# A change to a kernel

A Trainium2 kernel in Tile for eight cores. Each change is traced through the code before it is run; then its result is given, and at the end why.

## The inputs

From the reference program:

~~~python
kernel_name = 'mk_xattn_ffn_d1_seqx_r4_77a25b'
~~~

The reference program's inputs, by name, type and shape, before any split over the cores:

~~~text
x: bfloat16 [4, 1024, 256]
ctx_1024: bfloat16 [4, 154, 256]
L0_xattn_ln_m_g: bfloat16 [256]
L0_xattn_ln_m_b: bfloat16 [256]
L0_xattn_ln_l_g: bfloat16 [256]
L0_xattn_ln_l_b: bfloat16 [256]
L0_xattn_Wq: bfloat16 [256, 1024]
L0_xattn_Wkv: bfloat16 [256, 2048]
L0_xattn_Wout: bfloat16 [1024, 256]
L0_ffn_Wg: bfloat16 [256, 8]
L0_ffn_bg: bfloat16 [8]
L0_ffn_W1: bfloat16 [8, 256, 1024]
L0_ffn_b1: bfloat16 [8, 1024]
L0_ffn_W2: bfloat16 [8, 1024, 256]
L0_ffn_b2: bfloat16 [8, 256]
~~~

## The kernel

This version passes the check below.

~~~python
from contextlib import ExitStack
from concourse import mybir, bass
from concourse.replica_groups import get_cc_xor_peer_info
F32 = mybir.dt.float32
BF = mybir.dt.bfloat16
I32 = mybir.dt.int32
AF = mybir.ActivationFunctionType
ALU = mybir.AluOpType
AX = mybir.AxisListType
R_MAX, R_MIN = 1e25, 1e-30
def input_shard_spec():
    return {
        "x": (("core_a", "core_b"), None, None),
        "ctx_1024": (("core_a", "core_b"), None, None),
    }
def exact(tc, ins, xown, gbf, idn, wg, bgr, pri, w1, w2, b1f, fin):
    nc = tc.nc
    x, ctx = ins["x"], ins["ctx_1024"]
    EPS = 1e-5
    KS = [128] * 9 + [26]
    with (
        tc.sbuf_pool(name="ec", bufs=1) as cp,
        tc.sbuf_pool(name="ew", bufs=1) as wp,
        tc.psum_pool(name="es", bufs=1) as ps,
        tc.psum_pool(name="eg", bufs=2) as pg,
    ):
        src = cp.tile([128, 10, 256], BF, name="src")
        nc.vector.memset(src[:, 9, :], 0.0)
        nc.sync.dma_start(out=src[:, 0:8, :], in_=x[0].rearrange("(t p) d -> p t d", p=128))
        nc.sync.dma_start(out=src[:, 8, :], in_=ctx[0, 0:128, :])
        nc.sync.dma_start(out=src[0:26, 9, :], in_=ctx[0, 128:154, :])
        wq = cp.tile([128, 2, 1024], BF, name="wq")
        nc.sync.dma_start(out=wq[:], in_=ins["L0_xattn_Wq"].rearrange("(k p) n -> p k n", p=128))
        wkv = cp.tile([128, 2, 2048], BF, name="wkv")
        nc.sync.dma_start(out=wkv[:], in_=ins["L0_xattn_Wkv"].rearrange("(k p) n -> p k n", p=128))
        wo = cp.tile([128, 8, 256], BF, name="wo")
        nc.sync.dma_start(out=wo[:], in_=ins["L0_xattn_Wout"].rearrange("(j p) n -> p j n", p=128))
        b2 = cp.tile([8, 256], BF, name="b2")
        nc.sync.dma_start(out=b2[:], in_=ins["L0_ffn_b2"][:, :])
        def norms(n, get, dst, a, b, nm):
            mv = cp.tile([128, n, 2], F32, name=nm + "v")
            r = cp.tile([128, n], F32, name=nm + "r")
            for t in range(n):
                st = wp.tile([128, 6], F32, name="st")
                nc.vector.bn_stats(out=st[:], in_=get(t))
                nc.vector.bn_aggr(out=mv[:, t, :], in_=st[:])
            nc.gpsimd.tensor_scalar(out=r[:], in0=mv[:, :, 1], scalar1=a, scalar2=b, op0=ALU.mult, op1=ALU.add)
            nc.scalar.activation(r[:], r[:], AF.Sqrt)
            nc.vector.reciprocal(r[:], r[:])
            for t in range(n):
                nc.gpsimd.tensor_scalar(out=dst[:, t, :], in0=get(t), scalar1=mv[:, t, 0:1], scalar2=r[:, t:t + 1], op0=ALU.subtract, op1=ALU.mult)
        latT = cp.tile([128, 2, 1280], BF, name="latT")
        ownT = cp.tile([128, 2, 512], BF, name="ownT")
        xh = cp.tile([128, 12, 256], BF, name="xh")
        ch = cp.tile([128, 2, 256], BF, name="ch")
        norms(12, lambda t: src[:, t, :] if t < 8 else xown[:, t - 8, :], xh, 1.0 + EPS, EPS * EPS, "nx")
        norms(2, lambda t: src[:, 8 + t, :], ch, 1.0, EPS, "nc")
        for t in range(14):
            hat = xh[:, t, :] if t < 12 else ch[:, t - 12, :]
            dst, c0 = (ownT, (t - 8) * 128) if 8 <= t < 12 else (latT, (t if t < 8 else t - 4) * 128)
            g = pg.tile([128, 2, 128], BF, name="g")
            gi = 0 if t < 12 else 2
            for k in range(2):
                nc.tensor.transpose(g[:, k, :], hat[:, k * 128:(k + 1) * 128], idn[:])
                nc.scalar.activation(dst[:, k, c0:c0 + 128], g[:, k, :], AF.Identity, bias=gbf[:, gi + 1, k:k + 1], scale=gbf[:, gi, k:k + 1])
        OT = cp.tile([128, 8, 512], BF, name="OT")
        for j in range(8):
            KT = wp.tile([128, 1178], BF, name="KT")
            QT = wp.tile([128, 512], BF, name="QT")
            V = wp.tile([128, 10, 128], BF, name="V")
            for c0, n in ((0, 512), (512, 512), (1024, 154)):
                g = pg.tile([128, 512], F32, name="g")
                for k in range(2):
                    nc.tensor.matmul(g[:, 0:n], wkv[:, k, j * 128:(j + 1) * 128], latT[:, k, c0:c0 + n], start=(k == 0), stop=(k == 1))
                nc.scalar.copy(KT[:, c0:c0 + n], g[:, 0:n])
            g = pg.tile([128, 512], F32, name="g")
            for k in range(2):
                nc.tensor.matmul(g[:], wq[:, k, j * 128:(j + 1) * 128], ownT[:, k, :], start=(k == 0), stop=(k == 1))
            nc.scalar.copy(QT[:], g[:])
            for t0, n in ((0, 4), (4, 4), (8, 2)):
                g = pg.tile([128, 4, 128], F32, name="g")
                for t in range(n):
                    for k in range(2):
                        nc.tensor.matmul(g[:, t, :], latT[:, k, (t0 + t) * 128:(t0 + t + 1) * 128], wkv[:, k, 1024 + j * 128:1024 + (j + 1) * 128], start=(k == 0), stop=(k == 1))
                nc.scalar.copy(V[:, t0:t0 + n, :], g[:, 0:n, :])
            Or = wp.tile([128, 4, 2, 64], F32, name="Or")
            sm = wp.tile([128, 4, 2, 1], F32, name="sm")
            for i in range(2):
                hs = slice(64 * i, 64 * i + 64)
                for q in range(4):
                    S = ps.tile([128, 1178], F32, name="S")
                    for c0, n in ((0, 512), (512, 512), (1024, 154)):
                        nc.tensor.matmul(S[:, c0:c0 + n], QT[hs, q * 128:(q + 1) * 128], KT[hs, c0:c0 + n], start=True, stop=True)
                    Sb = wp.tile([128, 1178], F32, name="Sb", bufs=1)
                    nc.scalar.copy(Sb[:], S[:])
                    m = wp.tile([128, 1], F32, name="m")
                    nc.vector.reduce_max(m[:], Sb[:], axis=AX.X)
                    nc.gpsimd.tensor_scalar(out=m[:], in0=m[:], scalar1=-0.125, scalar2=None, op0=ALU.mult)
                    P = wp.tile([128, 1178], BF, name="P")
                    nc.scalar.activation(P[:], Sb[:], AF.Exp, bias=m[:], scale=0.125, accum_out=sm[:, q, i, :])
                    T = ps.tile([128, 10, 128], BF, name="T")
                    PT = wp.tile([128, 10, 128], BF, name="PT")
                    for t in range(10):
                        nc.tensor.transpose(T[0:KS[t], t, :], P[:, t * 128:t * 128 + KS[t]], idn[:])
                    nc.scalar.copy(PT[:, 0:9, :], T[:, 0:9, :])
                    nc.scalar.copy(PT[0:26, 9, :], T[0:26, 9, :])
                    O = ps.tile([128, 64], F32, name="O")
                    for t in range(10):
                        nc.tensor.matmul(O[:], PT[0:KS[t], t, :], V[0:KS[t], t, hs], start=(t == 0), stop=(t == 9))
                    nc.scalar.copy(Or[:, q, i, :], O[:])
            On = wp.tile([128, 4, 2, 64], BF, name="On")
            nc.vector.reciprocal(sm[:], sm[:])
            nc.gpsimd.tensor_tensor(On[:], Or[:], sm[:].to_broadcast([128, 4, 2, 64]), op=ALU.mult)
            g = pg.tile([128, 512], BF, name="g")
            for q in range(4):
                nc.tensor.transpose(g[:, q * 128:(q + 1) * 128], On[:, q].rearrange("p a b -> p (a b)"), idn[:])
            nc.scalar.copy(OT[:, j, :], g[:])
        x1 = cp.tile([128, 4, 256], F32, name="x1")
        def add(q, g, scale):
            y = wp.tile([128, 256], F32, name="y")
            nc.scalar.activation(y[:], g[:], AF.Copy, scale=scale)
            nc.gpsimd.tensor_tensor(x1[:, q, :], y[:], x1[:, q, :], op=ALU.add)
        nc.gpsimd.tensor_copy(x1[:], xown[:])
        for q in range(4):
            g = pg.tile([128, 256], F32, name="g")
            for j in range(8):
                nc.tensor.matmul(g[:], OT[:, j, q * 128:(q + 1) * 128], wo[:, j, :], start=(j == 0), stop=(j == 7))
            add(q, g, 1.0)
        xn = cp.tile([128, 4, 256], BF, name="xn")
        norms(4, lambda t: x1[:, t, :], xn, 1.0, EPS, "nz")
        xnT = cp.tile([128, 2, 512], BF, name="xnT")
        for k in range(2):
            g = pg.tile([128, 512], BF, name="g")
            for t in range(4):
                nc.tensor.transpose(g[:, t * 128:(t + 1) * 128], xn[:, t, k * 128:(k + 1) * 128], idn[:])
            nc.scalar.copy(xnT[:, k, :], g[:])
        ones = cp.tile([1, 128], BF, name="ones")
        nc.vector.memset(ones[:], 1.0)
        g = pg.tile([128, 4, 8], F32, name="g")
        for t in range(4):
            nc.tensor.matmul(g[:, t, :], ones[:], bgr[:], start=True, stop=False)
            for k in range(2):
                nc.tensor.matmul(g[:, t, :], xnT[:, k, t * 128:(t + 1) * 128], wg[:, k, :], start=False, stop=(k == 1))
        mx = cp.tile([128, 4, 1], F32, name="mx")
        lg = cp.tile([128, 4, 8], F32, name="lg")
        oh = cp.tile([128, 4, 8], F32, name="oh")
        ex = cp.tile([128, 4, 8], F32, name="ex")
        wt = cp.tile([128, 4, 1], F32, name="wt")
        nc.vector.reduce_max(mx[:], g[:], axis=AX.X)
        nc.vector.tensor_tensor(lg[:], g[:], mx[:].to_broadcast([128, 4, 8]), op=ALU.subtract)
        nc.scalar.activation(ex[:], lg[:], AF.Exp)
        nc.vector.reduce_sum(wt[:], ex[:], axis=AX.X)
        nc.vector.reciprocal(wt[:], wt[:])
        nc.vector.scalar_tensor_tensor(out=oh[:], in0=lg[:], scalar=0.0, in1=pri[:], op0=ALU.is_ge, op1=ALU.mult)
        nc.vector.reduce_max(mx[:], oh[:], axis=AX.X)
        nc.vector.tensor_tensor(oh[:], pri[:], mx[:].to_broadcast([128, 4, 8]), op=ALU.is_equal)
        ohb = cp.tile([128, 4, 8], BF, name="ohb")
        nc.vector.tensor_copy(ohb[:], oh[:])
        nc.vector.tensor_tensor(oh[:], oh[:], wt[:].to_broadcast([128, 4, 8]), op=ALU.mult)
        g = pg.tile([8, 512], BF, name="g")
        for t in range(4):
            nc.tensor.transpose(g[0:8, t * 128:(t + 1) * 128], ohb[:, t, :], idn[:])
        ohT = cp.tile([8, 512], BF, name="ohT")
        nc.vector.tensor_copy(ohT[:], g[:])
        for q in range(4):
            g = pg.tile([128, 256], F32, name="g")
            nc.tensor.matmul(g[:], ohT[:, q * 128:(q + 1) * 128], b2[:], start=True, stop=True)
            add(q, g, wt[:, q, :])
        for e in range(8):
            hT = wp.tile([128, 8, 512], BF, name="hT")
            for c in range(8):
                g = pg.tile([128, 512], F32, name="g")
                for k in range(2):
                    nc.tensor.matmul(g[:], w1[:, e, k, c * 128:(c + 1) * 128], xnT[:, k, :], start=(k == 0), stop=(k == 1))
                nc.scalar.activation(hT[:, c, :], g[:], AF.Silu, bias=b1f[:, e, c:c + 1])
            for q in range(4):
                g = pg.tile([128, 256], F32, name="g")
                for c in range(8):
                    nc.tensor.matmul(g[:], hT[:, c, q * 128:(q + 1) * 128], w2[:, e, c, :], start=(c == 0), stop=(c == 7))
                add(q, g, oh[:, q, e:e + 1])
        nc.gpsimd.tensor_copy(fin[:], x1[:])
def kernel(tc, ins, outs):
    nc = tc.nc
    out = outs[0][:, :, :].flatten_outer_dims()
    x, ctx = ins["x"], ins["ctx_1024"]
    with (
        tc.sbuf_pool(name="const", bufs=1) as cp,
        tc.sbuf_pool(name="work", bufs=2) as wp,
        ExitStack() as att,
    ):
        ppool = att.enter_context(tc.sbuf_pool(name="pp", bufs=4))
        ap = att.enter_context(tc.sbuf_pool(name="ap", bufs=1))
        ps = att.enter_context(tc.psum_pool(name="ps", bufs=2))
        po = att.enter_context(tc.psum_pool(name="po", bufs=1))
        pg = att.enter_context(tc.psum_pool(name="pg", bufs=2))
        def load(eng, shape, src, nm, pool=None):
            t = (pool or cp).tile(shape, BF, name=nm)
            eng.dma_start(out=t[:], in_=src)
            return t
        xs = ap.tile([128, 8, 256], BF, name="xs")
        for g in range(2):
            nc.sync.dma_start(out=xs[:, g * 4:g * 4 + 4, :], in_=x[0, g * 512:(g + 1) * 512, :].rearrange("(t p) d -> p t d", p=128))
        one = cp.tile([128, 1], F32, name="one")
        nc.vector.memset(one[:], 1.0)
        dmy = cp.tile([128, 1], F32, name="dmy")
        gb = cp.tile([128, 4, 2], BF, name="gb")
        cs = ap.tile([128, 2, 256], BF, name="cs")
        nc.scalar.dma_start(out=cs[:, 0, :], in_=ctx[0, 0:128, :])
        nc.scalar.dma_start(out=cs[0:26, 1, :], in_=ctx[0, 128:154, :])
        nc.scalar.preload_act_table_set("natural_log_exp_and_others")
        nc.scalar.activation(dmy[:], one[:], AF.Exp)
        for i, nm in enumerate(("ln_l_g", "ln_l_b", "ln_m_g", "ln_m_b")):
            eng = nc.sync if i < 2 else nc.scalar
            eng.dma_start(out=gb[:, i, :], in_=ins["L0_xattn_" + nm].rearrange("(k p) -> p k", p=128))
        pid = nc.sync.partition_id()
        own0 = nc.sync.snap((pid % 2) * 512)
        wkv = ins["L0_xattn_Wkv"].rearrange("(k p) n -> p k n", p=128)
        wk = load(nc.sync, [128, 2, 512], wkv[:, :, bass.ds(own0, 512)], "wk", ap)
        wq = load(nc.sync, [128, 2, 512], ins["L0_xattn_Wq"].rearrange("(k p) n -> p k n", p=128)[:, :, bass.ds(own0, 512)], "wq", ap)
        wv = load(nc.sync, [128, 2, 512], wkv[:, :, bass.ds(nc.sync.snap(own0 + 1024), 512)], "wv", ap)
        xown = load(nc.sync, [128, 4, 256], x[0, bass.ds(own0, 512), :].rearrange("(t p) d -> p t d", p=128), "xown")
        wo = load(nc.sync, [128, 4, 256], ins["L0_xattn_Wout"][bass.ds(own0, 512), :].rearrange("(j p) n -> p j n", p=128), "wo")
        wg = load(nc.sync, [128, 2, 8], ins["L0_ffn_Wg"].rearrange("(k p) n -> p k n", p=128), "wg")
        bgr = load(nc.sync, [1, 8], ins["L0_ffn_bg"][None, :], "bgr")
        b2 = load(nc.sync, [128, 8, 2], ins["L0_ffn_b2"].rearrange("e (c p) -> p e c", p=128), "b2")
        b1 = load(nc.sync, [128, 8, 8], ins["L0_ffn_b1"].rearrange("e (c p) -> p e c", p=128), "b1")
        b1z = cp.tile([128, 1024], BF, name="b1z")
        nc.gpsimd.memset(b1z[:], 0.0)
        nc.sync.dma_start(out=b1z[0:8, :], in_=ins["L0_ffn_b1"][:, :])
        b1f = cp.tile([128, 8, 8], F32, name="b1f")
        b2f = cp.tile([128, 8, 2], F32, name="b2f")
        w1 = cp.tile([128, 8, 2, 1024], BF, name="w1")
        w2 = cp.tile([128, 8, 8, 256], BF, name="w2")
        for e in range(8):
            nc.sync.dma_start(out=w1[:, e, :, :], in_=ins["L0_ffn_W1"][e].rearrange("(k p) n -> p k n", p=128))
            nc.sync.dma_start(out=w2[:, e, :, :], in_=ins["L0_ffn_W2"][e].rearrange("(k p) n -> p k n", p=128))
        EPS = 1e-5
        wz = cp.tile([128, 512], BF, name="wz")
        nc.vector.memset(wz[:], 0.0)
        def warm(pool, name, n, rhs=None, lhsT=None):
            z = pool.tile([128, 512], F32, name=name)
            lhsT = wz[:, 0:128] if lhsT is None else lhsT
            for _ in range(n):
                nc.tensor.matmul(z[0:lhsT.shape[1], :], lhsT, wz[:] if rhs is None else rhs, start=True, stop=True)
        warm(pg, "g", 12)
        idn = cp.tile([128, 128], BF, name="idn")
        nc.gpsimd.memset(idn[:], 0.0)
        nc.gpsimd.affine_select(out=idn[:], in_=idn[:], pattern=[[-1, 128]], compare_op=ALU.not_equal, fill=1.0, base=0, channel_multiplier=1)
        allf = cp.tile([128, 4, 8, 256], BF, name="allf")
        latT = ap.tile([128, 2, 1184], BF, name="latT")
        nc.gpsimd.memset(latT[:, :, 1178:1184], 0.0)
        V = ap.tile([128, 9, 8, 65], BF, name="V")
        Vt = ap.tile([128, 2, 2, 65], BF, name="Vt")
        mv = cp.tile([128, 10, 2], F32, name="mv")
        nc.vector.memset(mv[:, 8:10, :], 1.0)
        sd = cp.tile([128, 10], F32, name="sd")
        rs = cp.tile([128, 10], F32, name="rs")
        nmx = cp.tile([128, 10], F32, name="nmx")
        xh = ap.tile([128, 10, 256], BF, name="xh")
        gbf = cp.tile([128, 4, 2], F32, name="gbf")
        XA, XB = 1.0 + EPS, EPS * EPS
        eps = cp.tile([128, 2], F32, name="eps")
        nc.vector.memset(eps[:, 0:1], EPS)
        nc.vector.memset(eps[:, 1:2], XB)
        def lnT(t0, n, col, gi, parts):
            for t in range(t0, t0 + n):
                p = parts[t - t0]
                src = xs[:, t, :] if t < 8 else cs[0:p, t - 8, :]
                if t in (1, 5):
                    nc.scalar.activation(xh[0:p, t, :], src, AF.Identity, bias=nmx[0:p, t:t + 1], scale=rs[0:p, t:t + 1])
                    continue
                nc.vector.tensor_scalar(out=xh[0:p, t, :], in0=src, scalar1=mv[0:p, t, 0:1], scalar2=rs[0:p, t:t + 1], op0=ALU.subtract, op1=ALU.mult)
            w = sum(parts)
            tp = pg.tile([128, 2, 512], BF, name="g")
            for k in range(2):
                c = 0
                for t in range(t0, t0 + n):
                    p = parts[t - t0]
                    nc.tensor.transpose(tp[:, k, c:c + p], xh[0:p, t, k * 128:(k + 1) * 128], idn[0:p, 0:p])
                    c += p
            if t0 < 8:
                nc.scalar.activation(latT[:, 0, col:col + w], tp[:, 0, 0:w], AF.Identity, bias=gbf[:, gi + 1, 0:1], scale=gbf[:, gi, 0:1])
            for k in range(t0 < 8, 2):
                nc.vector.tensor_scalar(out=latT[:, k, col:col + w], in0=tp[:, k, 0:w], scalar1=gbf[:, gi, k:k + 1], scalar2=gbf[:, gi + 1, k:k + 1], op0=ALU.mult, op1=ALU.add)
        plan = {}
        def at(b, j, t, fn, *a):
            plan.setdefault((b, j, t), []).append(lambda: fn(*a))
        QT = [ap.tile([128, 2, 512], BF, name=f"QT{j}") for j in range(4)]
        KT = [ap.tile([128, 1184], BF, name=f"KT{j}") for j in range(4)]
        KP = []
        def kproj(j, c0, n, ev=None):
            g = pg.tile([128, 512], F32, name="g")
            for k in range(2):
                nc.tensor.matmul(g[:, 0:n], wk[:, k, j * 128:(j + 1) * 128], latT[:, k, c0:c0 + n], start=(k == 0), stop=(k == 1))
            if ev == 3:
                KP.append(g)
            elif ev is None:
                nc.vector.tensor_copy(KT[j][:, c0:c0 + n], g[:, 0:n])
            else:
                nc.scalar.copy(KT[j][:, c0:c0 + n], g[:, 0:n])
        def qproj(j, b):
            g = pg.tile([128, 512], F32, name="g")
            for k in range(2):
                nc.tensor.matmul(g[:], wq[:, k, j * 128:(j + 1) * 128], latT[:, k, bass.ds(own_pe if b else oth_pe, 512)], start=(k == 0), stop=(k == 1))
            nc.vector.tensor_copy(QT[j][:, b, :], g[:])
        def vproj(j, t0, n):
            g = pg.tile([128, 2, 128], F32, name="g")
            for t in range(n):
                for k in range(2):
                    nc.tensor.matmul(g[:, t, :], latT[:, k, (t0 + t) * 128:(t0 + t) * 128 + 128], wv[:, k, j * 128:(j + 1) * 128], start=(k == 0), stop=(k == 1))
            nc.vector.tensor_copy(V[:, t0:t0 + n, 2 * j:2 * j + 2, 0:64], g[:, 0:n, :].rearrange("p t (a b) -> p t a b", a=2))
        def vtail(h):
            g = pg.tile([128, 128], F32, name="g")
            for c in range(4):
                j = 2 * h + c // 2
                for k in range(2):
                    nc.tensor.matmul(g[32 * c:32 * c + 32, :], latT[:, k, 1152:1184], wv[:, k, j * 128:(j + 1) * 128], start=(k == 0), stop=(k == 1), skip_group_check=True, tile_position=(0, 32 * c))
            nc.vector.tensor_copy(Vt[:, h, :, 0:64], g[:].rearrange("p (a b) -> p a b", a=2))
        def hat(t):
            if t in (1, 5):
                nc.scalar.activation(xh[:, t, :], xs[:, t, :], AF.Identity, bias=nmx[:, t:t + 1], scale=rs[:, t:t + 1])
            else:
                nc.vector.tensor_scalar(out=xh[:, t, :], in0=xs[:, t, :], scalar1=mv[:, t, 0:1], scalar2=rs[:, t:t + 1], op0=ALU.subtract, op1=ALU.mult)
        def xT(g):
            tp = [ps.tile([128, 512], BF, name="S") for _ in range(2)]
            for t in (0, 2, 1, 3):
                for k in range(2):
                    nc.tensor.transpose(tp[k][:, t * 128:(t + 1) * 128], xh[:, g * 4 + t, k * 128:(k + 1) * 128], idn[:])
            return tp
        def evT(g, tp, k):
            dst = latT[:, k, g * 512:(g + 1) * 512]
            if k:
                nc.vector.tensor_scalar(out=dst, in0=tp[1][:], scalar1=gbf[:, 0, 1:2], scalar2=gbf[:, 1, 1:2], op0=ALU.mult, op1=ALU.add)
            else:
                nc.scalar.activation(dst, tp[0][:], AF.Identity, bias=gbf[:, 1, 0:1], scale=gbf[:, 0, 0:1])
        def rstd(c0, n):
            x = c0 < 8
            nc.scalar.activation(sd[:, c0:c0 + n], mv[:, c0:c0 + n, 1], AF.Ln, scale=XA if x else 1.0, bias=eps[:, 1:2] if x else eps[:, 0:1])
            nc.scalar.activation(rs[:, c0:c0 + n], sd[:, c0:c0 + n], AF.Exp, scale=-0.5)
        def rmean(c0, n):
            nc.vector.scalar_tensor_tensor(out=nmx[:, c0:c0 + n], in0=mv[:, c0:c0 + n, 0], scalar=-1.0, in1=rs[:, c0:c0 + n], op0=ALU.mult, op1=ALU.mult)
        def vfirst(t):
            z = pg.tile([128, 8, 64], F32, name="g")
            for k in range(2):
                nc.tensor.matmul(z[:], latT[:, k, t * 128:(t + 1) * 128], wv[:, k, :], start=(k == 0), stop=(k == 1))
            if t:
                nc.vector.tensor_copy(V[:, t, :, 0:64], z[:])
            else:
                nc.scalar.copy(V[:, t, :, 0:64], z[:])
        with tc.manual_schedule(engines={mybir.EngineType.PE, mybir.EngineType.DVE, mybir.EngineType.Activation}):
            ST = {}
            def bs(t):
                ST[t] = wp.tile([128, 6], F32, name="st", bufs=4)
                p = 26 if t == 9 else 128
                nc.vector.bn_stats(out=ST[t][0:p, :], in_=xs[:, t, :] if t < 8 else cs[0:p, t - 8, :])
            def ba(t):
                p = 26 if t == 9 else 128
                nc.vector.bn_aggr(out=mv[0:p, t, :], in_=ST[t][0:p, :])
            bs(0)
            for t in range(1, 5):
                bs(t)
                ba(t - 1)
            rstd(0, 4)
            nc.vector.tensor_copy(gbf[:], gb[:])
            bs(5)
            ba(4)
            rmean(0, 4)
            for t in (0, 1, 2, 3):
                hat(t)
            tp0 = xT(0)
            own_pe = nc.tensor.snap(nc.tensor.partition_id() % 2 * 512)
            oth_pe = nc.tensor.snap(512 - own_pe)
            oth_q = [oth_pe, nc.tensor.snap(oth_pe + 256)]
            evT(0, tp0, 0)
            bs(6)
            ba(5)
            evT(0, tp0, 1)
            bs(7)
            ba(6)
            ba(7)
            kproj(0, 0, 512, 3)
            rstd(4, 4)
            rmean(4, 4)
            for t in (5, 4, 6, 7):
                hat(t)
            vfirst(0)
            tp1 = xT(1)
            bs(8)
            bs(9)
            evT(1, tp1, 0)
            evT(1, tp1, 1)
            nc.scalar.copy(KT[0][:, 0:512], KP[0][:])
            qh = [po.tile([128, 256], F32, name=f"O{i}") for i in range(2)]
            for i in range(2):
                for k in range(2):
                    nc.tensor.matmul(qh[i][:], wq[:, k, 0:128], latT[:, k, bass.ds(oth_q[i], 256)], start=(k == 0), stop=(k == 1))
            ba(8)
            ba(9)
            rstd(8, 2)
            nc.vector.tensor_copy(QT[0][:, 0, 0:256], qh[0][:])
            nc.scalar.copy(QT[0][:, 0, 256:512], qh[1][:])
        at(0, 0, 0, vfirst, 1)
        at(0, 0, 0, kproj, 0, 512, 512)
        at(0, 0, 0, vfirst, 2)
        at(0, 0, 1, vfirst, 3)
        at(0, 0, 1, lnT, 8, 2, 1024, 2, [128, 26])
        nc.gpsimd.memset(V[:, :, :, 64:65], 1.0)
        nc.gpsimd.memset(Vt[:, :, :, 64:65], 1.0)
        nc.gpsimd.tensor_copy(b1f[:], b1[:])
        nc.gpsimd.tensor_copy(b2f[:], b2[:])
        pri = cp.tile([128, 4, 8], F32, name="pri")
        for e in range(8):
            nc.gpsimd.memset(pri[:, :, e:e + 1], float(8 - e))
        onb = cp.tile([128, 128], BF, name="onb")
        nc.gpsimd.memset(onb[:], 1.0)
        tri = cp.tile([128, 128], BF, name="tri")
        nc.gpsimd.memset(tri[:], 1.0)
        nc.gpsimd.affine_select(out=tri[:], in_=tri[:], pattern=[[1, 128]], compare_op=ALU.is_gt, fill=0.0, base=0, channel_multiplier=-1)
        iof = cp.tile([128, 512], mybir.dt.float16, name="iof")
        nc.gpsimd.iota(iof[:], pattern=[[1, 512]], base=0, channel_multiplier=0, allow_small_or_imprecise_dtypes=True)
        xsT = cp.tile([128, 2, 1024], BF, name="xsT")
        nc.gpsimd.memset(xsT[:, :, 512:1024], 0.0)
        ye = [cp.tile([128, 2, 512], BF, name=f"ye{i}") for i in range(2)]
        for i in range(2):
            nc.gpsimd.memset(ye[i][:], 0.0)
        OT = [[ap.tile([128, 512], BF, name=f"OT{b}{j}") for j in range(4)] for b in range(2)]
        send = ap.tile([128, 1028], BF, name="send")
        sendp = send[:, 0:1024].rearrange("p (t d) -> p t d", t=4)
        recv = ap.tile([128, 1028], BF, name="recv")
        recvp = recv[:, 0:1024].rearrange("p (t d) -> p t d", t=4)
        R = cp.tile([128, 2, 8, 4], F32, name="R")
        lim = cp.tile([128, 2, 2], F32, name="lim")
        x1 = cp.tile([128, 4, 256], F32, name="x1")
        def finT(b, j, On):
            g = pg.tile([128, 512], BF, name="g")
            for q in range(4):
                nc.tensor.transpose(g[:, q * 128:(q + 1) * 128], On[:, q, :], idn[:])
            nc.vector.tensor_copy(OT[b][j][:], g[:])
        def wout(b, hf, js, fn):
            g = pg.tile([128, 2, 256], F32, name="g")
            for qq in range(2):
                q = hf * 2 + qq
                for j in js:
                    nc.tensor.matmul(g[:, qq, :], OT[b][j][:, q * 128:(q + 1) * 128], wo[:, j, :], start=(j == js[0]), stop=(j == js[-1]))
            fn(slice(hf * 2, hf * 2 + 2), g)
        part = ap.tile([128, 4, 256], F32, name="part")
        def to_part(hs, g):
            nc.vector.tensor_copy(part[:, hs, :], g[:])
        def to_send(hs, g):
            nc.vector.tensor_tensor(sendp[:, hs, :], g[:], part[:, hs, :], op=ALU.add)
        W = []
        def pre(hf):
            if not hf:
                W.extend([pg.tile([128, 2, 256], F32, name="g") for _ in range(2)])
            for qq in range(2):
                q = hf * 2 + qq
                nc.tensor.matmul(W[hf][:, qq, :], idn[:], xown[:, q, :], start=(qq == 0), stop=False, skip_group_check=True)
                for j in range(3):
                    nc.tensor.matmul(W[hf][:, qq, :], OT[1][j][:, q * 128:(q + 1) * 128], wo[:, j, :], start=False, stop=False, skip_group_check=True)
        def limits(b):
            v = R[:, b].rearrange("p a b -> p (a b)")
            nc.vector.tensor_reduce(out=lim[:, b, 0:1], in_=v, axis=AX.X, op=ALU.max)
            nc.vector.tensor_reduce(out=lim[:, b, 1:2], in_=v, axis=AX.X, op=ALU.min)
        cb = cp.tile([128, 2, 4, 8], F32, name="cb")
        def gate_rows():
            g = pg.tile([128, 2, 4, 8], F32, name="g")
            for k in range(2):
                nc.tensor.matmul(g[:, 0], onb[:], wg[:, k:k + 1, :].to_broadcast([128, 4, 8]), start=(k == 0), stop=(k == 1))
            nc.tensor.matmul(g[:, 1], onb[0:1, :], bgr[:].unsqueeze(1).to_broadcast([1, 4, 8]), start=True, stop=True)
            nc.vector.tensor_copy(cb[:], g[:])
        def exchange():
            limits(0)
            nc.vector.memset(send[:, 1026:1028], 0.0)
            nc.vector.tensor_copy(send[:, 1024:1026], lim[:, 0, :])
            with tc.collective(replica_groups=[list(range(8))], shared_outs=[recv[:]], sems=1) as cc:
                for arm in tc.SwitchCoreId([mybir.EngineType.Pool]):
                    to = get_cc_xor_peer_info(arm.logical, 1, node_id_4=arm.node_id_4)
                    cc.remote_dma(recv[:], send[:], remote_sem=cc.sems[0], pid=to.peer_pid, routing_id=to.peer_routing_id, dma_engine_mask=to.peer_dma_mask)
                    back = get_cc_xor_peer_info(arm.logical ^ 1, 1, node_id_4=arm.node_id_4)
                    cc.wait_inc(cc.sems[0], back.peer_dma_mask.bit_count(), acquire=[recv[:]])
        vgroups = [(4, 2), (6, 2), (8, 1)]
        for n, (t0, w) in enumerate(vgroups):
            at(0, 0, 2 * n + 1, vproj, 0, t0, w)
        at(0, 0, 2, kproj, 0, 1024, 160)
        at(0, 0, 3, kproj, 1, 1024, 160)
        at(0, 0, 4, qproj, 0, 1)
        at(0, 0, 5, qproj, 1, 0)
        at(0, 0, 6, qproj, 1, 1)
        at(0, 0, 7, vtail, 0)
        for j in range(1, 4):
            for n, (t0, w) in enumerate(vgroups):
                at(1, j - 1, n + 4, vproj, j, t0, w)
            at(1, j - 1, 0, kproj, j, 512, 512)
        at(1, 0, 2, kproj, 1, 0, 512)
        at(0, 1, 2, qproj, 2, 0)
        at(0, 1, 4, kproj, 2, 1024, 160)
        at(0, 1, 5, qproj, 2, 1)
        at(0, 1, 7, kproj, 2, 0, 512)
        at(0, 2, 2, qproj, 3, 0)
        at(0, 2, 3, kproj, 3, 1024, 160)
        at(0, 2, 5, qproj, 3, 1)
        at(0, 2, 6, vtail, 1)
        at(0, 2, 8, kproj, 3, 0, 512)
        for hf in range(2):
            at(0, 3, 3 + 3 * hf, wout, 0, hf, [0, 1, 2], to_part)
            at(1, 3, 2, wout, 0, hf, [3], to_send)
            at(1, 3, 4 + 2 * hf, pre, hf)
        at(1, 3, 2, exchange)
        at(0, 3, 7, gate_rows)
        units = []
        for j in range(4):
            for b in range(2):
                units += [(b, j, t) for t in range(9)]
                if j % 2 == 0 and b == 0:
                    units.append((b, j, 9))
        St, Pt, Oa = {}, {}, {}
        def emit_s(u):
            b, j, t = u
            S = ps.tile([128, 2, 512], F32, name="S")
            St[u] = S
            if t < 9:
                for i in range(2):
                    nc.tensor.matmul(S[:, i, :], KT[j][64 * i:64 * i + 64, t * 128:t * 128 + 128], QT[j][64 * i:64 * i + 64, b, :], start=True, stop=True)
            else:
                for c in range(4):
                    jj, bb = j + c // 2, c % 2
                    for i in range(2):
                        nc.tensor.matmul(S[32 * c:32 * c + 32, i, :], KT[jj][64 * i:64 * i + 64, 1152:1184], QT[jj][64 * i:64 * i + 64, bb, :], start=True, stop=True, skip_group_check=True, tile_position=(64 * i, 32 * c))
        def av(b, j, t, P):
            O = Oa[(b, j)]
            c = 2 * (j % 2) + b
            for i in range(2):
                for q in range(4):
                    if t < 9:
                        nc.tensor.matmul(O[i][:, q, :], P[:, i, q * 128:(q + 1) * 128], V[:, t, 2 * j + i, :], start=(t == 0 and q == 0), stop=False, skip_group_check=True)
                    else:
                        nc.tensor.matmul(O[i][:, q, :], P[32 * c:32 * c + 26, i, q * 128:(q + 1) * 128], Vt[32 * c:32 * c + 26, j // 2, i, :], start=False, stop=(q == 3), skip_group_check=True, tile_position=(32 * c, 0))
        emit_s(units[0])
        emit_s(units[1])
        for n, u in enumerate(units):
            b, j, t = u
            if t < 9:
                P = ppool.tile([128, 2, 512], BF, name="P")
            else:
                P = wp.tile([128, 2, 512], BF, name="Pt")
                Pt[j // 2] = P
            nc.scalar.activation(P[:], St[u][:], AF.Exp, scale=0.125)
            if n + 2 < len(units):
                emit_s(units[n + 2])
            if t == 0:
                Oa[(b, j)] = [po.tile([128, 4, 65], F32, name=f"O{i}") for i in range(2)]
            if t == 0 and n:
                late = P
            elif t < 9:
                if t == 1 and n > 1:
                    av(b, j, 0, late)
                av(b, j, t, P)
            if (t == 8 and (j % 2 or b)) or t == 9:
                av(b, j, 9, Pt[j // 2])
                O = Oa[(b, j)]
                On = wp.tile([128, 4, 128], BF, name="On")
                if (b, j) == (1, 3):
                    break
                for i in range(2):
                    r = R[:, b, 2 * j + i, :].unsqueeze(2)
                    nc.vector.reciprocal(r, O[i][:, :, 64:65])
                    nc.vector.tensor_tensor(On[:, :, i * 64:(i + 1) * 64], O[i][:, :, 0:64], r.to_broadcast([128, 4, 64]), op=ALU.mult)
                nb, nj = (1, j) if b == 0 else (0, j + 1)
                plan.setdefault((nb, nj, 1), []).insert(0, lambda b=b, j=j, On=On: finT(b, j, On))
            for fn in plan.get(u, []):
                fn()
        mv2 = cp.tile([128, 4, 2], F32, name="mv2")
        sd2 = cp.tile([128, 4, 1], F32, name="sd2")
        lnv = cp.tile([128, 4, 1], F32, name="lnv")
        r2 = cp.tile([128, 4, 1], F32, name="r2")
        nm2 = cp.tile([128, 4, 1], F32, name="nm2")
        x1b = cp.tile([128, 4, 256], BF, name="x1b")
        xn = cp.tile([128, 4, 256], BF, name="xn")
        xT2 = cp.tile([128, 2, 2, 256], BF, name="xT2")
        mc = cp.tile([128, 4, 8], F32, name="mc")
        off = cp.tile([128, 4, 8], F32, name="off")
        lg = cp.tile([128, 4, 8], F32, name="lg")
        mx = cp.tile([128, 4, 1], F32, name="mx")
        oh = cp.tile([128, 4, 8], F32, name="oh")
        el = cp.tile([128, 4, 8], F32, name="el")
        ex = cp.tile([128, 4, 8], F32, name="ex")
        mp8 = cp.tile([128, 4, 1], F32, name="mp8")
        ohl = cp.tile([128, 4, 2, 8], BF, name="ohl")
        cs2 = cp.tile([128, 4, 8], F32, name="cs2")
        pos = cp.tile([128, 4, 1], F32, name="pos")
        G = cp.tile([128, 4, 512], BF, name="G")
        ci = cp.tile([1, 16], I32, name="ci")
        out_hi = cp.tile([128, 2], F32, name="out_hi")
        out_lo = cp.tile([128, 2], F32, name="out_lo")
        badv = cp.tile([128, 2], BF, name="badv")
        bad = cp.tile([1, 1], I32, name="bad")
        nbs = cp.tile([1, 1], F32, name="nbs")
        se = cp.tile([128, 4, 1], F32, name="se")
        wt = cp.tile([128, 4, 1], F32, name="wt")
        with tc.manual_schedule(engines={mybir.EngineType.PE, mybir.EngineType.DVE, mybir.EngineType.Activation}):
            for i in range(2):
                nc.vector.reciprocal(R[:, 1, 6 + i, :].unsqueeze(2), O[i][:, :, 64:65])
            nc.vector.tensor_tensor(On[:, :, 0:64], O[0][:, :, 0:64], R[:, 1, 6, :].unsqueeze(2).to_broadcast([128, 4, 64]), op=ALU.mult)
            for q in (0, 2):
                nc.vector.tensor_tensor(On[:, q:q + 2, 64:128], O[1][:, q:q + 2, 0:64], R[:, 1, 7, q:q + 2].unsqueeze(2).to_broadcast([128, 2, 64]), op=ALU.mult)
            tr = [ps.tile([128, 256], BF, name="S") for _ in range(2)]
            for q in range(4):
                nc.tensor.transpose(tr[q // 2][:, q % 2 * 128:q % 2 * 128 + 128], On[:, q, :], idn[:])
            nc.vector.tensor_copy(OT[1][3][:, 0:256], tr[0][:])
            nc.scalar.copy(OT[1][3][:, 256:512], tr[1][:])
            for q in range(4):
                nc.tensor.matmul(W[q // 2][:, q % 2, :], idn[:], recvp[:, q, :], start=False, stop=False, skip_group_check=True)
            for q in range(4):
                nc.tensor.matmul(W[q // 2][:, q % 2, :], OT[1][3][:, q * 128:(q + 1) * 128], wo[:, 3, :], start=False, stop=(q % 2 == 1), skip_group_check=True)
            warm(po, "O0", 3)
            st2 = [wp.tile([128, 6], F32, name="st", bufs=4) for _ in range(4)]
            def bs2(t):
                nc.vector.bn_stats(out=st2[t][:], in_=W[t // 2][:, t % 2, :])
            def ba2(t):
                nc.vector.bn_aggr(out=mv2[:, t, :], in_=st2[t][:])
            bs2(0)
            bs2(1)
            ba2(0)
            nc.scalar.copy(x1b[:, 2:4, :], W[1][:])
            nc.scalar.copy(x1b[:, 0:2, :], W[0][:])
            bs2(2)
            ba2(1)
            bs2(3)
            ba2(2)
            ba2(3)
            tg = {}
            for hf in (1, 0):
                tg[hf] = ps.tile([128, 2, 256], BF, name="S")
                for k in range(2):
                    for q in range(2):
                        nc.tensor.transpose(tg[hf][:, k, q * 128:(q + 1) * 128], x1b[:, hf * 2 + q, k * 128:(k + 1) * 128], idn[:])
            nc.scalar.copy(xT2[:, 1], tg[1][:])
            nc.scalar.activation(lnv[:], mv2[:, :, 1:2], AF.Ln, bias=eps[:, 0:1])
            nc.scalar.activation(r2[:], lnv[:], AF.Exp, scale=-0.5)
            nc.scalar.activation(sd2[:], lnv[:], AF.Exp, scale=0.5)
            nc.vector.tensor_tensor(mc[:], cb[:, 0], mv2[:, :, 0:1].to_broadcast([128, 4, 8]), op=ALU.mult)
            nc.vector.scalar_tensor_tensor(out=nm2[:], in0=mv2[:, :, 0:1], scalar=-1.0, in1=r2[:], op0=ALU.mult, op1=ALU.mult)
            nc.vector.tensor_copy(xT2[:, 0], tg[0][:])
            warm(po, "O0", 1)
            lgp = po.tile([128, 4, 8], F32, name="O1")
            for t in (2, 3, 0, 1):
                for k in range(2):
                    nc.tensor.matmul(lgp[:, t, :], xT2[:, t // 2, k, t % 2 * 128:t % 2 * 128 + 128], wg[:, k, :], start=(k == 0), stop=(k == 1))
            warm(po, "O0", 5)
            nc.scalar.copy(x1[:, 0:2, :], W[0][:])
            for t in (2, 3):
                nc.scalar.activation(xn[:, t, :], W[1][:, t - 2, :], AF.Identity, bias=nm2[:, t, :], scale=r2[:, t, :])
            nc.scalar.copy(x1[:, 2:4, :], W[1][:])
            nc.vector.tensor_tensor(off[:], cb[:, 1], sd2[:].to_broadcast([128, 4, 8]), op=ALU.mult)
            nc.vector.tensor_tensor(off[:], off[:], mc[:], op=ALU.subtract)
            for t in range(2):
                nc.gpsimd.tensor_scalar(out=xn[:, t, :], in0=x1[:, t, :], scalar1=mv2[:, t, 0:1], scalar2=r2[:, t, :], op0=ALU.subtract, op1=ALU.mult)
            nc.vector.tensor_tensor(lg[:], lgp[:], off[:], op=ALU.add)
            nc.vector.reduce_max(mx[:], lg[:], axis=AX.X)
            nc.vector.tensor_tensor(lg[:], lg[:], mx[:].to_broadcast([128, 4, 8]), op=ALU.subtract)
            nc.vector.scalar_tensor_tensor(out=oh[:], in0=lg[:], scalar=0.0, in1=pri[:], op0=ALU.is_ge, op1=ALU.mult)
            nc.vector.tensor_tensor(el[:], lg[:], r2[:].to_broadcast([128, 4, 8]), op=ALU.mult)
            nc.vector.reduce_max(mp8[:], oh[:], axis=AX.X)
            nc.scalar.activation(ex[:], el[:], AF.Exp)
            nc.scalar.activation(dmy[:], ex[:, 0, 0:1], AF.Silu)
            nc.vector.tensor_tensor(ohl[:, :, 0, :], pri[:], mp8[:].to_broadcast([128, 4, 8]), op=ALU.is_equal)
            nc.vector.tensor_tensor(ohl[:, :, 1, :], pri[:], mp8[:].to_broadcast([128, 4, 8]), op=ALU.is_lt)
            cum = ps.tile([128, 4, 8], F32, name="S")
            nc.tensor.matmul(cum[:], tri[:], ohl[:, :, 0, :], start=True, stop=False, skip_group_check=True)
            for t in range(3):
                nc.tensor.matmul(cum[:, t + 1:4, :], onb[:], ohl[:, t, 0:1, :].to_broadcast([128, 3 - t, 8]), start=False, stop=False, skip_group_check=True)
            for t in range(4):
                nc.tensor.matmul(cum[:], onb[:], ohl[:, t, 1:2, :].to_broadcast([128, 4, 8]), start=False, stop=(t == 3), skip_group_check=True)
            cnt = ps.tile([1, 16], F32, name="S")
            for t in range(4):
                nc.tensor.matmul(cnt[:], onb[:, 0:1], ohl[:, t, :, :].rearrange("p a b -> p (a b)"), start=(t == 0), stop=(t == 3))
            warm(po, "O0", 2)
            nc.vector.tensor_tensor(cs2[:], ohl[:, :, 0, :], cum[:], op=ALU.mult)
            nc.vector.tensor_scalar(out=ci[:, 0:8], in0=cnt[:, 0:8], scalar1=64.0, scalar2=None, op0=ALU.max)
            nc.vector.reduce_sum(pos[:], cs2[:], axis=AX.X)
            nc.vector.tensor_copy(ci[:, 8:16], cnt[:, 8:16])
            for t in range(4):
                nc.vector.tensor_scalar(out=G[:, t, :], in0=iof[:], scalar1=pos[:, t, :], scalar2=None, op0=ALU.is_equal)
            limits(1)
            nc.vector.tensor_copy(lim[:, 0, :], recv[:, 1024:1026])
            nc.vector.tensor_scalar(out=out_hi[:], in0=lim[:, :, 0], scalar1=R_MAX, scalar2=None, op0=ALU.is_gt)
            nc.vector.tensor_scalar(out=out_lo[:], in0=lim[:, :, 1], scalar1=R_MIN, scalar2=None, op0=ALU.is_lt)
            nc.vector.tensor_tensor(badv[:], out_hi[:], out_lo[:], op=ALU.add)
            gk = ps.tile([128, 512], F32, name="S")
            for t in range(4):
                nc.tensor.matmul(gk[:], xn[:, t, 0:128], G[:, t, :], start=(t == 0), stop=(t == 3))
            nc.scalar.copy(xsT[:, 0, 0:512], gk[:])
            gh = [ps.tile([128, 256], F32, name="S"), po.tile([128, 256], F32, name="O0")]
            for c in range(2):
                for t in range(4):
                    nc.tensor.matmul(gh[c][:], xn[:, t, 128:256], G[:, t, c * 256:(c + 1) * 256], start=(t == 0), stop=(t == 3))
            nbad = po.tile([1, 2], F32, name="O1")
            nc.tensor.matmul(nbad[:], onb[:, 0:1], badv[:], start=True, stop=True)
            nc.vector.tensor_copy(xsT[:, 1, 0:256], gh[0][:])
            nc.scalar.copy(xsT[:, 1, 256:512], gh[1][:])
            nc.vector.reduce_sum(se[:], ex[:], axis=AX.X)
            nc.vector.reciprocal(wt[:], se[:])
            nc.vector.reduce_sum(nbs[:], nbad[:], axis=AX.X)
            nc.vector.tensor_copy(bad[:], nbs[:])
        WHY = "a count of 0/1 rows over this core's 512 tokens lies in [0, 512]"
        def regs(eng, c0, lo):
            return nc.values_load_multi_w_load_instructions(ci[0:1, c0:c0 + 8], engines=[eng], min_val=lo, max_val=512, skip_runtime_bounds_check_because=WHY)[1]
        n_pe = regs(mybir.EngineType.PE, 0, 64)
        n_act = regs(mybir.EngineType.Activation, 0, 64)
        n_dve = regs(mybir.EngineType.DVE, 0, 64)
        s_pool = regs(mybir.EngineType.Pool, 8, 0)
        s_dve = regs(mybir.EngineType.DVE, 8, 0)
        att.close()
        mo = att.enter_context(tc.sbuf_pool(name="mo", bufs=1))
        mp = att.enter_context(tc.sbuf_pool(name="mp", bufs=2))
        hp = att.enter_context(tc.psum_pool(name="hp", bufs=2))
        yp = att.enter_context(tc.psum_pool(name="yp", bufs=1))
        gp = att.enter_context(tc.psum_pool(name="gp", bufs=2))
        yT = mo.tile([128, 2, 1024], BF, name="yT")
        GT = mo.tile([128, 4, 512], BF, name="GT")
        for e in range(0, 8, 4):
            four = range(e, e + 4)
            nc.tensor.move_shape([nc.tensor.shape_register(i) for i in four], [[(1, n_pe[i])] for i in four])
            nc.tensor.move_shape([nc.tensor.shape_register(8 + i) for i in four], [[(0, n_pe[i])] for i in four])
            nc.scalar.move_shape([nc.scalar.shape_register(i) for i in four], [[(1, n_act[i]), (512, 2)] for i in four])
            nc.vector.move_shape([nc.vector.shape_register(i) for i in four], [[(1, n_dve[i])] for i in four])
        def ffn1(e):
            if e:
                xe = mp.tile([128, 2, 512], BF, name="xe", bufs=3)
                if e == 1:
                    nc.vector.tensor_copy(xe[:], xsT[:, :, bass.ds(s_dve[e], 512)])
                else:
                    nc.gpsimd.tensor_copy(xe[:], xsT[:, :, bass.ds(s_pool[e], 512)])
            else:
                xe = xsT[:, :, 0:512]
            rp, rb, ra = nc.tensor.shape_register(e), nc.tensor.shape_register(8 + e), nc.scalar.shape_register(e)
            hT = mp.tile([128, 8, 512], BF, name="hT")
            def up(c0):
                for c in range(c0, c0 + 4, 2):
                    g = hp.tile([128, 2, 512], F32, name="h")
                    for cc in range(2):
                        cols = slice((c + cc) * 128, (c + cc + 1) * 128)
                        for k in range(2):
                            nc.tensor.matmul(g[:, cc, :].shape_from_register(rp), w1[:, e, k, cols], xe[:, k, :].shape_from_register(rp), start=(k == 0), stop=False)
                        nc.tensor.matmul(g[:, cc, :].shape_from_register(rp), b1z[:, cols], idn[:, e:e + 1].to_broadcast([128, 512]).shape_from_register(rb), start=False, stop=True)
                    nc.scalar.activation(hT[:, c:c + 2, :].shape_from_register(ra), g[:].shape_from_register(ra), AF.Silu)
            return hT, rp, up
        def ffn2(e, hT, rp):
            rv = nc.vector.shape_register(e)
            for k in range(2):
                y = yp.tile([128, 512], F32, name=f"y{k}")
                for c in range(8):
                    nc.tensor.matmul(y[:].shape_from_register(rp), w2[:, e, c, k * 128:(k + 1) * 128], hT[:, c, :].shape_from_register(rp), start=(c == 0), stop=(c == 7))
                nc.vector.tensor_scalar(out=ye[e % 2][:, k, :].shape_from_register(rv), in0=y[:].shape_from_register(rv), scalar1=b2f[:, e, k:k + 1], scalar2=None, op0=ALU.add)
            nc.vector.tensor_copy(yT[:, :, bass.ds(s_dve[e], 512)], ye[e % 2][:])
            if e < 4:
                g = gp.tile([128, 512], BF, name="gt")
                for t in range(4):
                    nc.tensor.transpose(g[:, t * 128:(t + 1) * 128], G[:, t, e * 128:(e + 1) * 128], idn[:])
                nc.vector.tensor_copy(GT[:, e, :], g[:])
        nxt = ffn1(0)
        nxt[2](0)
        nxt[2](4)
        for e in range(8):
            cur = nxt
            if e < 7:
                nxt = ffn1(e + 1)
                nxt[2](0)
            ffn2(e, *cur[:2])
            if e < 7:
                nxt[2](4)
        warm(yp, "y0", 1, rhs=ye[1][:, 1, :])
        ys = mo.tile([128, 4, 256], BF, name="ys")
        for hf in range(2):
            g = gp.tile([128, 2, 2, 128], BF, name="gt")
            for q in range(2):
                for k in range(2):
                    c0 = (hf * 2 + q) * 128
                    nc.tensor.transpose(g[:, q, k, :], yT[:, k, c0:c0 + 128], idn[:])
            if hf:
                nc.vector.tensor_copy(ys[:, hf * 2:hf * 2 + 2, :], g[:].rearrange("p a b c -> p a (b c)"))
            else:
                nc.scalar.copy(ys[:, hf * 2:hf * 2 + 2, :], g[:].rearrange("p a b c -> p a (b c)"))
        fin = cp.tile([128, 4, 256], BF, name="fin")
        warm(yp, "y1", 2, rhs=yT[:, 1, 0:512])
        for t in range(4):
            g = (gp if t % 2 else hp).tile([128, 256], F32, name="gt" if t % 2 else "h")
            for q in range(4):
                nc.tensor.matmul(g[:], GT[:, q, t * 128:(t + 1) * 128], ys[:, q, :], start=(q == 0), stop=(q == 3))
            nc.vector.scalar_tensor_tensor(out=fin[:, t, :], in0=g[:], scalar=wt[:, t, :], in1=x1[:, t, :], op0=ALU.mult, op1=ALU.add)
        att.close()
        nbad_r = nc.values_load(bad[0:1, 0:1], min_val=0, max_val=512, skip_runtime_bounds_check_because="a sum of 0/1/2 over 256 values lies in [0, 512]")
        with tc.collective(replica_groups=[list(range(8))], shared_outs=[allf[:]], sems=4, stream="gather") as cc:
            with tc.If(nbad_r > 0):
                exact(tc, ins, xown, gbf, idn, wg, bgr, pri, w1, w2, b1f, fin)
            for arm in tc.SwitchCoreId([mybir.EngineType.Pool, mybir.EngineType.SP]):
                rank = arm.logical % 8
                if rank == 0:
                    cc.wait_entry_barrier(synchronizes=[allf[:]])
                    n = sum(get_cc_xor_peer_info(arm.logical + r, r, node_id_4=arm.node_id_4).peer_dma_mask.bit_count() for r in range(1, 8))
                    for t in range(4):
                        nc.sync.dma_start(out=out[t * 128:(t + 1) * 128, :], in_=fin[:, t, :])
                        cc.wait_inc(cc.sems[t], n, acquire=[allf[:, t]])
                        nc.sync.dma_start(out=out.rearrange("(r t p) d -> t p r d", t=4, p=128)[t][:, 1:8, :], in_=allf[:, t, 1:8])
                else:
                    to = get_cc_xor_peer_info(arm.logical, rank, node_id_4=arm.node_id_4)
                    for t in range(4):
                        cc.remote_dma(allf[:, t, rank], fin[:, t, :], remote_sem=cc.sems[t], pid=to.peer_pid, routing_id=to.peer_routing_id, dma_engine_mask=to.peer_dma_mask)
~~~

## The check

Each version is built for the chip and then run in the instruction-level simulator with its race detector on. The run must end, and the outputs must be finite and agree with the reference within bounds. A version can fail by a data race, a semaphore race, a deadlock, NaN or inf, wrong values, a read of memory that it has not written, or a refusal by the build. The simulator fills memory that was never written with NaN and refuses most reads of bytes that still belong to an earlier tile. Tile gives a tile its slot at its first write; tiles of one tag take their slots in the order in which the code first writes them, while other ready work may be reordered; a deadlock over slots is found when the kernel is built. The race detector takes semaphore waits and drains, with what follows from them, as order. Queue order serves between TensorE's matmuls and transposes, except in the row-tile case below; on another engine it does not order a compute instruction's write after an earlier compute instruction's read, whatever the distance. It also counts as data races, when nothing orders them, two engines on one PSUM bank and 32-partition quadrant, reads included; two matmuls from different row tiles of one tiling mode into one bank and quadrant; and two Pool instructions in which different Q7 cores both read or both write the same 16 partitions, the cores being counted from each operand's start partition. A wait on an engine's compute instruction covers its earlier compute instructions. Most reads of SBUF or PSUM bytes last written under another tensor's name are refused, padding included.

## Change 1, to the kernel above

~~~diff
--- before.py
+++ after.py
@@ -529,11 +529,14 @@
         def av(b, j, t, P):
             O = Oa[(b, j)]
             c = 2 * (j % 2) + b
-            for i in range(2):
-                for q in range(4):
-                    if t < 9:
-                        nc.tensor.matmul(O[i][:, q, :], P[:, i, q * 128:(q + 1) * 128], V[:, t, 2 * j + i, :], start=(t == 0 and q == 0), stop=False, skip_group_check=True)
-                    else:
+            for q in range(4):
+                if t < 9:
+                    for h in range(2):
+                        for g in range(2):
+                            i, r = g ^ h, slice(64 * g, 64 * g + 64)
+                            nc.tensor.matmul(O[i][:, q, :], P[r, i, q * 128:(q + 1) * 128], V[r, t, 2 * j + i, :], start=(t == 0 and q == 0 and h == 0), stop=False, skip_group_check=True)
+                else:
+                    for i in range(2):
                         nc.tensor.matmul(O[i][:, q, :], P[32 * c:32 * c + 26, i, q * 128:(q + 1) * 128], Vt[32 * c:32 * c + 26, j // 2, i, :], start=False, stop=(q == 3), skip_group_check=True, tile_position=(32 * c, 0))
         emit_s(units[0])
         emit_s(units[1])
~~~

### Trace

1. The diff has one hunk, inside `av(b, j, t, P)`.
 - Loop order: `for i` outside `for q` becomes `for q` outermost.
 - Units with t < 9: one 128-row matmul per (i, q) becomes two 64-row matmuls, through `for h`, `for g`, with `i, r = g ^ h, slice(64 * g, 64 * g + 64)`. Operands are `P[r, i, ...]` (SBUF, pool `pp`), `V[r, t, 2 * j + i, :]` (SBUF) and `O[i][:, q, :]` (PSUM tags `O0`, `O1` of `po`).
 - Start flag: `t == 0 and q == 0` gains `and h == 0`.
 - Units with t = 9: same matmul and arguments, now q outside i.
 - No semaphore, pool, tag or shape is added.

2. Names. Inside `av`, `g`, `h`, `i` and `r` are plain locals. The PSUM tiles called `g` elsewhere belong to other functions, and `av` reads none of them. The slice `r` does not touch the `r` of the finishing block, which is assigned there before use. Closed.

3. Banks. `Oa[(b, j)] = [po.tile([128, 4, 65], F32, name=f"O{i}") for i in range(2)]` gives 4 × 65 × 4 = 1040 bytes per partition per tile. PSUM tiles are padded to a bank, so O[0] is one bank and O[1] another. All four q columns of one i share one bank. The output covers 128 partitions, so every matmul writes all four quadrants of its bank.

4. Operand legality. For g = 1 the stationary operand is `P[64:128, i, q*128:(q+1)*128]` and the moving one `V[64:128, t, 2j+i, :]`, both bf16, both starting at partition 64, with K = 64, M = 128, N = 65. The row position follows from the operand's start partition, which the Trainium skill's TensorE page allows at 0/32/64/96. `emit_s` has operands of the same kind: `KT[j][64 * i:64 * i + 64, ...]` against `QT[j][64 * i:64 * i + 64, b, :]` without `tile_position`. Sizes and starts are legal here.

5. Arithmetic. For one q the four trips are:
 - h=0, g=0: i=0, rows 0–63 into O[0].
 - h=0, g=1: i=1, rows 64–127 into O[1].
 - h=1, g=0: i=1, rows 0–63 into O[1].
 - h=1, g=1: i=0, rows 64–127 into O[0].
 Each O[i] therefore gets both halves of the 128 tokens exactly once. As a sum this equals the old product.

6. Does the start flag still clear each bank once? At t = 0, q = 0, h = 0, trip g=0 has start on O[0] and trip g=1 has start on O[1]. The later trips of that unit, and all of t = 1..8, have start False. The clear covers the bank on all four quadrants, so the first writes at q = 1, 2, 3 find clear bits and overwrite, and the second halves find set bits and add. If the instructions ran strictly in order the flags would be right. The stop at t = 9, `q == 3`, still comes last for each i.

7. The t = 9 branch. `P[32c:32c+26]` at `tile_position=(32 * c, 0)` is unchanged; within one call c is fixed, so the eight matmuls use one 32-row tile. With q outermost they alternate O[0], O[1]. All of them are on one row tile, so queue order serves among themselves. Between them and the 64-row matmuls of t = 8 the tiling modes differ, while the check's named row-tile conflict is within one mode. Nothing new is needed from this branch.

8. Question: may two consecutive matmuls of different row tiles write one bank? Trip two of q = 0 (rows 64–127, O[1]) is followed directly by trip three (rows 0–63, O[1]). Both write `O[1][:, 0, :]`, the same bytes, in the same bank and all four quadrants. Both are 64-row tiles, at positions (64, 0) and (0, 0): one tiling mode, different row tiles.

9. What could order them? Both are TensorE instructions, written back to back. No engine's read of O[1] lies between them, and neither increments a semaphore that the other awaits in the printed code. Tile gives two TensorE instructions on one tile queue order only, and its remedy for row tiles is a separate PSUM tile for each, which these two do not have. The check accepts queue order between TensorE instructions except across row tiles. The Trainium skill's PSUM page quotes that different row tiles cannot access the same bank at the same time and leaves the synchronization to software; it records PSUM_COLLISION at four or more fp32 columns per matmul. Here N = 65, so that measured case applies. The suspicion does not close.

10. Does the TensorE page's statement that matmuls complete in program order rescue it? That is an order of start and end, while the same section describes row tiles overlapping with a start gap of about 4 ns. Two overlapping streams can write one bank in the same cycle even if the later one ends later. The rule of the check excludes this order across row tiles explicitly, so the statement does not close the question.

11. Does the XOR order separate the banks? In the pairs (trip 1, trip 2) and (trip 3, trip 4), the two row tiles do go to different banks. Between pairs it fails: trip 2 and trip 3 share O[1]. Trip 4 (rows 64–127, O[0]) is followed by trip 1 of the next q (rows 0–63, O[0]), the same bank at different columns. Trip 1 and trip 4 also share O[0] with two matmuls between. So the pairing protects within h, not across the change of h or of q.

12. First trip by hand. n = 0, u = (0, 0, 0): `if t == 0 and n` is false, `elif t < 9` holds, `t == 1` is false, and `av(0, 0, 0, P)` runs. Its second and third matmuls are the pair of step 8. A middle trip, (0, 0, 4), repeats it four times for q = 0..3. The last, (1, 3, 8), does likewise before `av(1, 3, 9, ...)`. Nine calls per (b, j) and eight (b, j) give 72 calls, every one holding the conflict.

13. Comparison with the unchanged row tiling: in `emit_s` row tile 64·i writes `S[:, i, :]`, and each i is 512 fp32, a whole bank of its own. For t = 9 there, `tile_position=(64 * i, 32 * c)` again keeps row tile i in bank i. That arrangement avoids the conflict; the new `av` does not, since both row tiles must add into each O[i].

14. Other possible faults. P is written by one ScalarE activation before `av`, and both halves of it are covered by that write. V's column 64 comes from the gpsimd memset over all partitions, and columns 0–63 from the `vfirst` and `vproj` copies. No unwritten byte is read. No slot lifetime changes, because no tile is added, so a deadlock over slots gains no cause. Wrong sums would be a consequence of the collision, met after the detector's report.

15. Weighing. The operands build, the sums and start flags are right in order, and slots are unchanged. The conflict of steps 8–12 is in the instruction stream on every schedule, from the first attention unit onward, with no semaphore between the two writers. The forecast is a data race on a PSUM bank between matmuls of row tiles 0 and 64.

Verdict before the run: it fails with a data race (chance of passing: 4 in 100).

### Result

The version failed with a data race.

~~~text
concourse.bass_interp.WorkerRaceCondition: Worker process crashed during simulation: 1 (exit code 1), 2 (exit code 1), 3 (exit code 1), 4 (exit code 1), 5 (exit code 1), 6 (exit code 1), 7 (exit code 1), 8 (exit code 1)
Worker 1 raised bass_rust.PsumBankConflict: PSUM bank conflict (core 0): PE WRITE(O1_362) and the earlier PE WRITE(O1_362) both use PSUM bank 5, partitions 0-31, and nothing orders them: the earlier instruction is PE instruction #106 and engine PE is only synchronized with PE instructions through #88. PSUM collision: two Tensor Engine matmuls from different row tiles (stationary operands at SBUF partitions 64 and 0, tiling mode 64x128) write the same PSUM bank quadrant (partitions 0-127 and 0-127) without ordering. The PE array runs different row tiles of one tiling mode concurrently; on trn2  [cut]
Prior Instruction I-364 :  PE Matmult out=[dt.float32@O1_362_set:[[260, 128], [1, 65]]] in=[dt.bfloat16@V_197_set+299585:[[4680, 64], [1, 65]], dt.bfloat16@P_356_set+66048:[[1024, 64], [1, 128]]] start_tensor_calc=True stop_tensor_calc=False tile_size=(64, 128) tile_position=(64, 0) ldweights=False  layer=timed_kernel
Current Instruction I-365 :  PE Matmult out=[dt.float32@O1_362_set:[[260, 128], [1, 65]]] in=[dt.bfloat16@V_197_set+65:[[4680, 64], [1, 65]], dt.bfloat16@P_356_set+512:[[1024, 64], [1, 128]]] start_tensor_calc=False stop_tensor_calc=False tile_size=(64, 128) tile_position=(0, 0) ldweights=False  layer=timed_kernel
Prior Instruction Traceback:
File "kernel.py", line 560, in kernel
av(b, j, t, P)
File "kernel.py", line 537, in av
nc.tensor.matmul(O[i][:, q, :], P[r, i, q * 128:(q + 1) * 128], V[r, t, 2 * j + i, :], start=(t == 0 and q == 0 and h == 0), stop=False, skip_group_check=True)
~~~

## Trying a fix

Steps 8, 9 and 11 found it: I-364, row tile 64, and I-365, row tile 0, both write O1_362 in bank 5. All eight banks are taken, so a repair needs an awaited read between the halves, plus one row tile per bank until then.

~~~diff
--- before.py
+++ after.py
@@ -530,11 +530,15 @@
             O = Oa[(b, j)]
             c = 2 * (j % 2) + b
-            for q in range(4):
-                if t < 9:
-                    for h in range(2):
+            if t < 9:
+                for h in (t % 2, 1 - t % 2):
+                    for q in range(4):
                         for g in range(2):
                             i, r = g ^ h, slice(64 * g, 64 * g + 64)
                             nc.tensor.matmul(O[i][:, q, :], P[r, i, q * 128:(q + 1) * 128], V[r, t, 2 * j + i, :], start=(t == 0 and q == 0 and h == 0), stop=False, skip_group_check=True)
-                else:
+                    if h == t % 2:
+                        for i in range(2):
+                            nc.vector.tensor_copy(R[:, b, 2 * j + i, :].unsqueeze(2), O[i][:, :, 64:65])
+            else:
+                for q in range(4):
                     for i in range(2):
                         nc.tensor.matmul(O[i][:, q, :], P[32 * c:32 * c + 26, i, q * 128:(q + 1) * 128], Vt[32 * c:32 * c + 26, j // 2, i, :], start=False, stop=(q == 3), skip_group_check=True, tile_position=(32 * c, 0))
~~~

Each VectorE copy waits for all four q writes of its bank, and the other row tile's writes wait for the copy. Alternating h by t keeps the row tile across units, and at t = 0 the start still comes first. R gets scratch values that reciprocal overwrites, so no space is added. The remaining risk is the read of an open accumulation group, which the PSUM page allows, or an ordering that Tile does not emit as expected. Chance of passing: 83 in 100.

The patched version passed the check.

The pass confirms for the check that an awaited VectorE read of each bank, once per unit with t < 9, is order enough between the halves, and that reading the open group is accepted here, where every matmul of the group has `skip_group_check=True`; the patched version was not run on a chip. The try's "a repair needs an awaited read" is too strong: undoing the split, or freeing PSUM banks so that each row tile has its own, would also remove the conflict. It cures the fault and keeps the split. It gives up any overlap of a unit's second halves with its first on the same bank. The alternating order and the copies were not tested apart.

## Why change 1 failed

The deciding rule is on the Trainium skill's PSUM page: different row tiles of one tiling mode may not access one bank and quadrant at once, and software must order them. Before the change each product for t < 9 took all 128 rows, so no second row tile of that mode wrote the bank.

That page measured the error on trn2 itself, so the fault is not the simulator's alone. This kernel on a chip: not run.

The trace in hindsight. The forecast was right, by the right cause. Steps 8 and 9 decided it.

One sentence of step 12 is false: "Nine calls per (b, j) and eight (b, j) give 72 calls, every one holding the conflict." The 72 calls with t < 9 do each hold it, but nine calls per (b, j) leaves out the t = 9 call; `av(b, j, 9, ...)` adds one per (b, j), so there are ten calls each and 80 in all.

The result settles step 10's doubt for the check: completion in program order does not count as order across row tiles. Step 7's claim about differing modes was not reached by the failing run. The patched version still has those t = 9 matmuls after the 64-row ones of t = 8 on the same banks, and it passed.

To carry over. When a matmul is split into row tiles, check that matmuls of different row tiles of one tiling mode, adjacent or not, never write the same PSUM bank and 32-partition quadrant unless a wait or an explicit drain orders them, across every loop change and not only inside the innermost pair.
